# A change to a kernel

A Trainium2 kernel in raw Bass. Each change is traced through the code before it is run; then its result is given, and at the end why.

## The inputs

From the reference program:

~~~python
kernel_name = 'mk_gnn_resnorm_d2_gnn_r8_460da1'
~~~

The reference program's inputs, by name, type and shape:

~~~text
x: float32 [12500, 64]
src: int32 [400000]
dst: int32 [400000]
edge_attr_3: float32 [400000, 3]
L0_gnn_g: float32 [64, 192]
L0_gnn_mu: float32 [3, 3]
L0_gnn_sigma: float32 [3, 3]
L0_gnn_root_w: float32 [64, 64]
L0_gnn_bias: float32 [64]
L1_gnn_W_self1: float32 [64, 64]
L1_gnn_W_neigh1: float32 [64, 64]
L1_gnn_b1: float32 [64]
L1_gnn_W_self2: float32 [64, 64]
L1_gnn_W_neigh2: float32 [64, 64]
L1_gnn_b2: float32 [64]
~~~

## The kernel

This version passes the check below. Parts that the changes do not touch are left out, as marked.

~~~python
from contextlib import ExitStack
import concourse.bass as bass
# ... lines 3 to 8 stand in the diff
P = 128
D = 64
K = 3
A = 3
TN = 125
LN_EPS = 1e-5
SIGMA_EPS = 1e-14
def gnn_kernel(nc, x, src, dst, attr, g, mu, sigma, root_w, bias, w_self1, w_neigh1, b1,
               w_self2, w_neigh2, b2, out):
    N = x.shape[0]
    E = src.shape[0]
    NT = N // TN
    NB = E // P
    CH = 125
    BC = NB // CH
    SB = 5
    NS = BC // SB
# ... lines 26 to 33 stand in the diff
            return ctx.enter_context(nc.sbuf_tensor(name, shape, dt))
        def ps(name, shape):
# ... lines 36 to 57 stand in the diff
        pidx = sb("pidx", [P, 1])
        ident = sb("ident", [P, P])
        later = sb("later", [P, P])
        tile_base = sb("tile_base", [P, NT])
        span = sb("span", [P, 2])
        spi = sb("spi", [P, 2], I32)
        sq_t = sb("sq_t", [P, 2])
# ... lines 65 to 72 stand in the diff
        w2 = sb("w2", [P, D])
        rcount = sb("rcount", [P, NT])
# ... lines 75 to 80 stand in the diff
        s_src = sem("s_src")
        s_attr = sem("s_attr")
        s_const = sem("s_const")
# ... lines 84 to 90 stand in the diff
        s_wt = sem("s_wt")
        s_wp = sem("s_wp")
# ... lines 93 to 126 stand in the diff
            last = 2 * D if n == 0 else 0
            def group(c, s, i):
                if n:
                    own = 0 if n == 1 else 2 * D
                    act.wait_ge(passes[n]["done"], 1)
                    act.wait_ge(e["tr"], c + 1)
                    act.copy(cat[0:TN, s, :, 0:D],
                             acc[0:TN, bass.ds(c * GT, GT), own:own + D]).then_inc(e["cata"], 1)
                act.wait_ge(e["tr"], c + 3)
# ... lines 136 to 142 left out
            if n == 0:
                act.wait_ge(e["finv"], 1)
                act.activation(f[:, :, 2 * D:3 * D], f[:, :, 0:D], ACT.Silu).then_inc(e["fina"], 1)
            if n != 1:
                act.wait_ge(e["finv"], 2)
                act.activation(f[:, :, D:2 * D], f[:, :, 0:D], ACT.Square).then_inc(e["fina"], 1)
                act.wait_ge(e["finv"], 3)
                act.activation(stat[0:TN, 2, :], stat[0:TN, 1, :], ACT.Sqrt, bias=eps_t[0:TN, :],
                               scale=1.0 / D).then_inc(e["fina"], 1)
        def epilogue_dve(dve, n, link):
            e, m = epis[n], passes[n]
# ... lines 154 to 160 stand in the diff
                dve.wait_ge(e["tr"], c + 1)
                if n == 0:
                    nc.vector.tensor_tensor(cat[0:TN, s, :, 0:K * D], acc[0:TN, bass.ds(c * GT, GT), 0:K * D],
                                            rc[:, :, None].broadcast_to([TN, GT, K * D]), ALU.mult).then_inc(e["catv"], 1)
                    dve.wait_ge(e["tr"], c + 3)
                    nc.vector.tensor_copy(catT[:, s, 1], ptr[s][1][:, 0:GT * TN].rearrange("p (t q) -> p t q", t=GT)).then_inc(e["evv"], 1)
                else:
                    nc.vector.tensor_tensor(cat[0:TN, s, :, D:2 * D], acc[0:TN, bass.ds(c * GT, GT), D:2 * D],
                                            rc[:, :, None].broadcast_to([TN, GT, D]), ALU.mult).then_inc(e["catv"], 1)
# ... lines 170 to 179 left out
                nc.vector.tensor_scalar(c, c, 0.0, None, ALU.max).then_inc(e["fin"], 1)
# ... lines 181 to 184 left out
                nc.vector.tensor_tensor(a, a, b, ALU.add).then_inc(e["finv"], 1)
                dve.wait_ge(e["fina"], 1)
                link(nc.vector.tensor_tensor(a, b, c, ALU.add))
            else:
                link(nc.vector.tensor_tensor(a, a, b, ALU.add))
                dve.sem_inc(e["finv"], 1)
            link(nc.vector.tensor_reduce(stat[0:TN, 0, :], a, AX_X, ALU.add))
            link(nc.vector.tensor_scalar(stat[0:TN, 0, :], stat[0:TN, 0, :], 1.0 / D, None, ALU.mult))
            nc.vector.tensor_tensor(a, a, stat[0:TN, 0, :, None].broadcast_to([TN, NT, D]), ALU.subtract).then_inc(e["finv"], 1)
            dve.wait_ge(e["fina"], 2 if n == 0 else 1)
            dve.wait_ge(e["finv"], 2)
            nc.vector.tensor_reduce(stat[0:TN, 1, :], b, AX_X, ALU.add).then_inc(e["finv"], 1)
# ... lines 197 to 202 stand in the diff
            sp.dma_start(dst_nat.bitcast(I32), nat(dst)).then_inc(s_load, 16)
            sp.dma_start(attr_nat.rearrange("p e a -> p (e a)"),
                         attr.rearrange("(q e) a -> q (e a)", q=CH)).then_inc(s_attr, 16)
            sp.dma_start(src_nat.bitcast(I32), nat(src)).then_inc(s_src, 16)
            for h in range(2):
                sp.dma_start(w0[h * D:(h + 1) * D, 0, :], g[:, h * D:(h + 1) * D]).then_inc(s_wt, 16)
            sp.dma_start(w0[0:D, 1, :], g[:, 2 * D:3 * D]).then_inc(s_wt, 16)
            sp.dma_start(w0[D:P, 1, :], root_w).then_inc(s_wt, 16)
# ... lines 211 to 216 stand in the diff
                sp.wait_ge(e["tr"], c + 1)
                sp.wait_ge(e["keep"], c + 1)
                sp.dma_start(cat[0:TN, s, :, 3 * D:4 * D],
                             xg[:, bass.ds(c * GT, GT), :]).then_inc(e[f"x{s}"], 16)
# ... lines 221 to 228 stand in the diff
        @block.gpsimd
        def _(pool):
            nc.gpsimd.iota(iota[:], pattern=[[1, P]], base=0, channel_multiplier=0,
                           allow_small_or_imprecise_dtypes=True).then_inc(s_const, 1)
            nc.gpsimd.iota(pidx[:], pattern=[[1, 1]], base=0, channel_multiplier=1,
# ... lines 234 to 254 stand in the diff
            act.dma_start(musig[:, 1, :], sigma.rearrange("k a -> (k a)").partition_broadcast(P)).then_inc(s_pre, 16)
            for j, b in enumerate((bias, b1, b2)):
                act.dma_start(bias_t[:, j, :], b.partition_broadcast(P)).then_inc(s_wt, 16)
            act.wait_ge(s_attr, 16)
            act.wait_ge(s_v, 1)
            for j in range(K * A):
                if j:
                    act.wait_ge(s_sq, 2 * j)
                act.activation(sq_nat, attr_nat[:, :, j % A], ACT.Square,
# ... lines 264 to 318 stand in the diff
                def group(c, s, i):
                    if n:
                        pe.wait_ge(e["cata"], c + 1)
                    else:
                        pe.wait_ge(e[f"x{s}"], 16 * (i + 1))
                    pe.wait_ge(e["catv"], c + 1)
                    for h in range(len(weights)):
                        for t in range(GT):
                            mm = pe.transpose(ptr[s][h][:, t * TN:(t + 1) * TN],
# ... lines 328 to 333 left out
                    for t in range(GT):
                        for h in range(len(weights)):
                            mm = pe.matmul(pout[s][0:TN, t * D:(t + 1) * D], catT[:, s, h, t, :], weights[h],
# ... lines 337 to 340 left out
        def _(dve):
            chain = [0]
            def link(ins):
                chain[0] += 1
                ins.then_inc(s_v, 1)
                dve.wait_ge(s_v, chain[0])
# ... lines 347 to 351 left out
            dve.wait_ge(s_const, 3)
            nc.vector.tensor_scalar(consts[:, 2, :], consts[:, 1, :], SIGMA_EPS, -2.0, ALU.add, ALU.mult)
            nc.vector.memset(eps_t[:], LN_EPS)
            link(nc.vector.tensor_scalar(ident[:], iota[:], pidx[:, 0:1], None, ALU.is_equal))
            nc.vector.reciprocal(consts[:, 3, :], consts[:, 2, :])
            link(nc.vector.tensor_scalar(later[:], iota[:], pidx[:, 0:1], None, ALU.is_gt))
            dve.wait_ge(s_load, 16)
# ... lines 359 to 364 stand in the diff
                if a == 0:
                    nc.vector.tensor_scalar(w_nat[:, k, :], sq_nat, consts[0:CH, 3, j:j + 1], None,
                                            ALU.mult).then_inc(s_sq, 1)
# ... lines 368 to 373 stand in the diff
            link(nc.vector.tensor_scalar(sq_t[0:CH], span[0:CH], 1.0 / TN, None, ALU.mult))
            link(nc.vector.tensor_copy(spi[0:CH], sq_t[0:CH]))
            link(nc.vector.tensor_copy(sq_t[0:CH], spi[0:CH]))
            for _ in range(1):
                link(nc.vector.scalar_tensor_tensor(fix[0:CH], sq_t[0:CH], float(TN), span[0:CH], ALU.mult, ALU.is_gt))
# ... lines 379 to 382 left out
            link(nc.vector.tensor_copy(win[0:CH, 0:1], sq_t[0:CH, 0:1]))
            link(nc.vector.tensor_tensor(win[0:CH, 1:2], sq_t[0:CH, 1:2], sq_t[0:CH, 0:1], ALU.subtract))
            nc.vector.tensor_scalar(win[0:CH, 1:2], win[0:CH, 1:2], 1.0, None, ALU.add).then_inc(s_wp, 1)
            for n, (f, k, m) in enumerate(evs):
# ... lines 387 to 424 stand in the diff
                        for t in range(NS):
                            nc.vector.tensor_tensor(
                                onehot[:, t, :, 0:TN],
# ... lines 428 to 445 stand in the diff
def kernel(**inputs):
    import numpy as np
    import concourse.bacc as bacc
    from concourse.bass_utils import run_bass_kernel_spmd
    nc = bacc.Bacc("TRN2", target_bir_lowering=False, num_devices=1)
    arrays, args = {}, []
    for name in _INS:
        a = np.ascontiguousarray(inputs[name])
        arrays[f"in_{name}"] = a
        args.append(nc.dram_tensor(f"in_{name}", a.shape, mybir.dt.from_np(a.dtype), kind="ExternalInput").ap())
    shape = arrays["in_x"].shape
    args.append(nc.dram_tensor("out", shape, F32, kind="ExternalOutput").ap())
# ... lines 458 to 460 left out
~~~

## The check

Each version is built for the chip and then run in the instruction-level simulator with its race detector on. The run must end, and the outputs must be finite and agree with the reference within bounds. A version can fail by a data race, a semaphore race, a deadlock, NaN or inf, wrong values, a read of memory that it has not written, or a refusal by the build. The simulator fills memory that was never written with NaN and refuses most reads of bytes that still belong to an earlier tile.

## Change 1, to the kernel above

~~~diff
--- before.py
+++ after.py
@@ -3,6 +3,9 @@
 from concourse import mybir
 F32 = mybir.dt.float32
 I32 = mybir.dt.int32
+I16 = mybir.dt.int16
+F16 = mybir.dt.float16
+BF16 = mybir.dt.bfloat16
 ALU = mybir.AluOpType
 ACT = mybir.ActivationFunctionType
 AX_X = mybir.AxisListType.X
@@ -26,8 +29,29 @@
     GT = 4
     NG = NT // GT
     assert NT * TN == N and NB * P == E and CH * BC == NB and NS * SB == BC and NG * GT == NT
+    PC = 50
+    PB = PC * BC
+    PAD = 3
+    GN = 5
+    TG = TN // GN
+    PAIRS = CH // 2
+    GP = 21
+    NGT = TN * GP
+    SQ = N // TN
+    CW = SQ * GN
+    KEY = 512
+    EXACT = 2048
+    SAFE = EXACT // (2 * P)
+    HALF = SQ // 2
+    MOST = 60
+    STORED = MOST + -(-2 * PAIRS // TG)
+    LP = (CH - PC) // 2
+    assert CW <= KEY and NGT >= PAIRS * (TG * NT // PAIRS + 2) and (LP + 1) * 2 > CH - PC
     AW = K * D + 1
     table1 = nc.dram_tensor("table_x1", [N, D], F32).ap()
+    w_dram = nc.dram_tensor("edge_weights", [P, K, NB], F32).ap()
+    group_dram = nc.dram_tensor("group_table", [2, NGT], I32).ap()
+    counts = nc.dram_tensor("counts", [STORED, TN, SQ, P], F16).ap()
     table2 = nc.dram_tensor("table_h", [N, D], F32).ap()
     with ExitStack() as ctx:
         def sb(name, shape, dt=F32):
@@ -36,22 +60,50 @@
             return ctx.enter_context(nc.psum_tensor(name, shape, F32))
         def sem(name):
             return ctx.enter_context(nc.semaphore(name))
-        src_col = sb("src_col", [P, NB], I32)
-        dst_col = sb("dst_col", [P, NB])
-        w_col = sb("w_col", [P, K, NB])
+        src_col = sb("src_col", [P, NB], I16)
+        dst_col = sb("dst_col", [P, NB], I16)
+        w_now = sb("w_now", [P, 2, K, BC])
+        key_col = sb("key_col", [P, PB + PAD])
+        sp_col = sb("sp_col", [P, PB + PAD])
         acc = sb("acc", [P, NT, AW])
         gath = sb("gath", [P, 2, BC, D])
-        wgath = sb("wgath", [P, BC, AW])
+        wide = sb("wide", [P, SQ * K * D // 2])
+        wgath = wide[:, 0:BC * AW].rearrange("p (b a) -> p b a", b=BC)
+        w_col = wide[:, 0:K * NB].rearrange("p (k b) -> p k b", k=K)
+        split = wide[:].bitcast(BF16).rearrange("p (s k d) -> p s k d", s=SQ, k=K)
+        tile_a = sb("tile_a", [P, SQ, P], F16)
+        cell_oh = sb("cell_oh", [P, 2, KEY], F16)
+        sp_oh = sb("sp_oh", [P, 2, P], F16)
+        iota_h = sb("iota_h", [P, KEY], F16)
+        zero_h = sb("zero_h", [P, P], F16)
+        key_base = sb("key_base", [P, 1])
+        group_first = sb("group_first", [P, GP + 1])
+        below = sb("below", [P, GP + 1])
+        gtab = sb("gtab", [P, 3, GP])
+        gtab_i = sb("gtab_i", [P, 2, GP], I32)
+        cell_max = sb("cell_max", [P, 2])
+        bad_col = sb("bad_col", [P, 1])
+        row = sb("row", [1, 3, P])
+        num = sb("num", [1, 8])
+        num_i = sb("num_i", [1, 8], I32)
+        dense_sum = sb("dense_sum", [P, D])
         onehot = sb("onehot", [P, NS, SB, P])
         idx = sb("idx", [P, 2, BC], I32)
         local = sb("local", [P, BC])
         acc_flat = acc[:].rearrange("p t a -> p (t a)")
         attr_nat = acc_flat[0:CH, 0:A * BC * P].rearrange("p (e a) -> p e a", a=A)
         w_nat = acc_flat[0:CH, A * BC * P:2 * A * BC * P].rearrange("p (k e) -> p k e", k=K)
-        dst_nat = wgath[:].rearrange("p b a -> p (b a)")[0:CH, 0:BC * P]
-        src_nat = gath[:].rearrange("p s b d -> p (s b d)")[0:CH, 0:BC * P]
+        ab = tile_a[:].rearrange("p s d -> p (s d)").bitcast(F32)
+        dst_nat = ab[0:CH, 0:BC * P]
+        src_nat = ab[0:CH, BC * P:2 * BC * P]
         sq_nat = onehot[:].rearrange("p n b c -> p (n b c)")[0:CH, 0:BC * P]
-        assert 2 * A * BC * P <= NT * AW and BC * P <= BC * AW
+        t_nat = [wide[0:CH, j * BC * P:(j + 1) * BC * P] for j in range(3)]
+        gflat = gath[:].rearrange("p s b d -> p (s b d)")
+        first_dst = gflat[0:TN, 0:PB]
+        unused = gflat[0:TN, BC * P // 2:BC * P // 2 + PB]
+        group_tab = acc[TN:TN + 1].rearrange("o t a -> o (t a)")[:, 0:2 * NGT].bitcast(I32) \
+            .rearrange("o (j g) -> o j g", j=2)
+        assert 2 * A * BC * P <= NT * AW and PB <= BC * P // 2
         musig = sb("musig", [P, 2, K * A])
         consts = sb("consts", [P, 4, K * A])
         iota = sb("iota", [P, P])
@@ -65,8 +117,9 @@
         fix = sb("fix", [P, 2])
         win = sb("win", [P, 2])
         win_tab = sb("win_tab", [1, 3, P], I32)
-        cat = sb("cat", [P, 2, GT, 2 * P])
-        catT = sb("catT", [P, 2, 2, GT, TN])
+        cat = wide[:, 0:2 * GT * 2 * P].rearrange("p (s t c) -> p s t c", s=2, t=GT)
+        catT = onehot[:].rearrange("p n b c -> p (n b c)")[:, 0:4 * GT * TN] \
+            .rearrange("p (s h t q) -> p s h t q", s=2, h=2, t=GT)
         bias_t = sb("bias_t", [P, 3, D])
         w0 = sb("w0", [P, 2, D])
         w1 = sb("w1", [P, D])
@@ -75,6 +128,7 @@
         stat = sb("stat", [P, 4, NT])
         eps_t = sb("eps_t", [P, 1])
         sums = ps("sums", [P, 512])
+        cells = ps("cells", [P, 512])
         ptr = [[ps(f"ptr{s}{h}", [P, 512]) for h in range(2)] for s in range(2)]
         pout = [ps(f"pout{s}", [P, 512]) for s in range(2)]
         s_load = sem("s_load")
@@ -84,7 +138,21 @@
         s_pre = sem("s_pre")
         s_sq = sem("s_sq")
         s_wexp = sem("s_wexp")
-        s_nat = [sem(f"s_nat{f}") for f in range(5)]
+        s_nat = [sem(f"s_nat{f}") for f in range(7)]
+        s_wdram = sem("s_wdram")
+        s_first = sem("s_first")
+        s_gdram = sem("s_gdram")
+        s_gtab = sem("s_gtab")
+        s_base = sem("s_base")
+        s_cready = sem("s_cready")
+        s_cused = sem("s_cused")
+        s_cells = sem("s_cells")
+        s_evac = sem("s_evac")
+        s_aout = sem("s_aout")
+        s_cmax = sem("s_cmax")
+        s_start = sem("s_start")
+        s_flag = sem("s_flag")
+        s_high = sem("s_high")
         s_tr = sem("s_tr")
         s_evv = sem("s_evv")
         s_eva = sem("s_eva")
@@ -93,34 +161,47 @@
         s_tab = sem("s_tab")
         s_v = sem("s_v")
         s_table = sem("s_table")
-        passes = []
-        for p in range(3):
-            passes.append({k: sem(f"s{p}_{k}") for k in (
-                "idx", "gath0", "gath1", "gfree", "wg", "local", "oh", "ohused", "added", "done")})
-        epis = []
-        for p in range(3):
-            epis.append({k: sem(f"e{p}_{k}") for k in (
-                "x0", "x1", "cata", "catv", "tr", "eva", "evv", "mm", "z", "keep", "fin", "finv", "fina", "seq")})
+        common = ("idx", "gath0", "gath1", "gfree", "local", "oh", "ohused", "added")
+        sage = ("done", "a0", "a1", "afree0", "afree1", "dense", "split", "splitv")
+        passes = [{k: sem(f"s{p}_{k}") for k in common + more} for p, more in enumerate((
+            ("wg", "w0", "w1", "done"), sage, sage, (), ()))]
+        common = ("catv", "tr", "eva", "mm", "z", "fin")
+        epis = [{k: sem(f"e{p}_{k}") for k in common + more} for p, more in enumerate((
+            ("x0", "x1", "evv", "keep", "finv", "fina"), ("cata",), ("cata", "finv", "fina")))]
         s_out = sem("s_out")
         s_tick = sem("s_tick")
+        s_tickv = sem("s_tickv")
         block = ctx.enter_context(nc.Block())
-        FIELDS = 5
+        FIELDS = 7
         EV = [(k, min(4, BC - k)) for k in range(0, BC, 4)]
         evs = [(f, k, m) for f in range(FIELDS) for k, m in EV]
-        nats = [src_nat, dst_nat] + [w_nat[:, k, :] for k in range(K)]
-        cols = [src_col[:], dst_col[:]] + [w_col[:, k, :] for k in range(K)]
+        nats = [src_nat, dst_nat, t_nat[2][0:PC], t_nat[0][0:PC]] + [w_nat[:, k, :] for k in range(K)]
+        cols = [src_col[:], dst_col[:], key_col[:, 0:PB], sp_col[:, 0:PB]] + [w_col[:, k, :] for k in range(K)]
+        firsts = [pout[0], pout[1], cells]
         banks = [ptr[0][0], ptr[0][1], ptr[1][0], ptr[1][1]]
-        def pairs(eng, n, body):
+        def pairs(eng, n, body, after=None):
             with eng.Fori(0, n // 2, 1) as i:
                 body(i * 2, 0, i)
                 body(i * 2 + 1, 1, i)
+                if after:
+                    after()
             if n % 2:
                 body(n - 1, 0, n // 2)
+        def counter(eng, name):
+            r = eng.alloc_register(name)
+            eng.reg_mov(r, 0)
+            return r
+        def within(v, lo, hi, why):
+            return nc.s_assert_within(v, lo, hi, skip_runtime_bounds_check_because=why)
+        def number(eng, j, lo, hi):
+            return eng.value_load(num_i[0:1, j:j + 1], min_val=lo, max_val=hi)
+        T_N, Q2, Q3, BAD = range(4)
         tables = [x, table1, table2]
         def evacuate(eng, n, f, k, m, done):
             eng.wait_ge(s_tr, n + 1)
             o = cols[f].rearrange("p (q k) -> p k q", k=BC)[:, k:k + m, :]
-            i = banks[n % 4][:, 0:m * CH].rearrange("p (k q) -> p k q", k=m)
+            nq = nats[f].shape[0]
+            i = banks[n % 4][:, 0:m * nq].rearrange("p (k q) -> p k q", k=m)
             (eng.copy if eng is nc.scalar else eng.tensor_copy)(o, i).then_inc(done, 1)
         def epilogue_act(act, n):
             e = epis[n]
@@ -154,7 +235,7 @@
             if n == 0:
                 link(nc.vector.tensor_scalar(rcount[0:TN, :], acc[0:TN, :, K * D], 1.0, None, ALU.max))
                 link(nc.vector.reciprocal(rcount[0:TN, :], rcount[0:TN, :]))
-            for free in ("tr", "z", "keep"):
+            for free in ("tr", "z", "keep")[:3 if n == 0 else 2]:
                 dve.sem_inc(e[free], 2)
             def group(c, s, i):
                 rc = rcount[0:TN, bass.ds(c * GT, GT)]
@@ -197,6 +278,36 @@
             dve.wait_ge(e["fina"], 3 if n == 0 else 2)
             link(nc.vector.reciprocal(stat[0:TN, 3, :], stat[0:TN, 2, :]))
             nc.vector.tensor_tensor(a, a, stat[0:TN, 3, :, None].broadcast_to([TN, NT, D]), ALU.mult).then_inc(e["fin"], 1)
+        def load_counts(sp, m):
+            sp.wait_ge(s_flag, 2)
+            with sp.If(number(sp, BAD, 0, 1) < 1):
+                sp.wait_ge(m["split"], 1)
+                n = number(sp, T_N, 1, MOST)
+                with sp.Fori(0, n, 1) as t:
+                    for h in range(2):
+                        sp.wait_ge(m[f"afree{h}"], t + 1)
+                        sp.dma_start(tile_a[0:TN, h * HALF:(h + 1) * HALF, :],
+                                     counts[bass.ds(t, 1), :, h * HALF:(h + 1) * HALF, :]
+                                     .rearrange("o p s d -> (o p) s d")).then_inc(m[f"a{h}"], 16)
+        def split_act(act, n):
+            m = passes[n + 1]
+            feat = (acc[0:TN, :, 0:D], acc[0:TN, :, 2 * D:3 * D])[n]
+            rest = acc[0:TN, :, D:2 * D]
+            act.wait_ge(epis[n]["fin"], 1)
+            act.sem_inc(m["split"], 1)
+            for k in range(K):
+                if k:
+                    act.wait_ge(m["splitv"], k)
+                act.copy(split[0:TN, :, k, :], feat if k == 0 else rest).then_inc(m["split"], 1)
+        def split_dve(n, link):
+            m, e = passes[n], nc.vector
+            feat = (acc[0:TN, :, 0:D], acc[0:TN, :, 2 * D:3 * D])[n - 1]
+            rest = acc[0:TN, :, D:2 * D]
+            for k in range(K - 1):
+                e.wait_ge(m["split"], k + 2)
+                e.tensor_tensor(rest, feat if k == 0 else rest, split[0:TN, :, k, :], ALU.subtract).then_inc(m["splitv"], 1)
+                e.wait_ge(m["splitv"], k + 1)
+            e.wait_ge(m["split"], K + 1)
         @block.sync
         def _(sp):
             nat = lambda a: a.rearrange("(q e) -> q e", q=CH)
@@ -211,6 +322,19 @@
             for t, a, b in ((w1, w_self1, w_neigh1), (w2, w_self2, w_neigh2)):
                 sp.dma_start(t[0:D, :], a).then_inc(s_wt, 16)
                 sp.dma_start(t[D:P, :], b).then_inc(s_wt, 16)
+            sp.wait_ge(s_evv, (len(evs) + 1) // 2)
+            sp.wait_ge(s_eva, len(evs) // 2)
+            sp.dma_start(w_dram, w_col).then_inc(s_wdram, 16)
+            sp.wait_ge(s_gtab, 1)
+            for j in range(2):
+                sp.dma_start(group_dram[j].rearrange("(q g) -> q g", q=TN), gtab_i[0:TN, j, :]).then_inc(s_gdram, 16)
+            sp.wait_ge(s_gdram, 32)
+            sp.dma_start(group_tab, group_dram.rearrange("(o j) g -> o j g", o=1)).then_inc(s_gdram, 16)
+            sp.wait_ge(s_wdram, 16)
+            def load_w(c, s, i):
+                sp.wait_ge(passes[0]["gfree"], c + 1)
+                sp.dma_start(w_now[:, s], w_dram[:, :, bass.ds(c * BC, BC)]).then_inc(passes[0][f"w{s}"], 16)
+            pairs(sp, CH, load_w)
             xg = x.rearrange("(t p) d -> p t d", p=TN)
             e = epis[0]
             def load_x(c, s, i):
@@ -221,8 +345,10 @@
             pairs(sp, NG, load_x)
             sp.wait_ge(epis[0]["fin"], 1)
             sp.dma_start(table1.rearrange("(t p) d -> p t d", p=TN), acc[0:TN, :, 0:D]).then_inc(s_table, 16)
+            load_counts(sp, passes[1])
             sp.wait_ge(epis[1]["fin"], 1)
             sp.dma_start(table2.rearrange("(t p) d -> p t d", p=TN), acc[0:TN, :, 2 * D:3 * D]).then_inc(s_table, 16)
+            load_counts(sp, passes[2])
             sp.wait_ge(epis[2]["fin"], 1)
             sp.dma_start(out.rearrange("(t p) d -> p t d", p=TN), acc[0:TN, :, 0:D]).then_inc(s_out, 16)
             sp.wait_ge(s_out, 16)
@@ -234,21 +360,29 @@
                            allow_small_or_imprecise_dtypes=True).then_inc(s_const, 1)
             nc.gpsimd.iota(tile_base[:], pattern=[[TN, NT]], base=0, channel_multiplier=0,
                            allow_small_or_imprecise_dtypes=True).then_inc(s_const, 1)
-            pool.wait_ge(s_const, 3)
-            for n, m in enumerate(passes):
-                if n:
-                    pool.wait_ge(s_table, 16 * n)
+            nc.gpsimd.iota(group_first[0:TN, :], pattern=[[GN, GP + 1]], base=0, channel_multiplier=GN * GP,
+                           allow_small_or_imprecise_dtypes=True).then_inc(s_const, 1)
+            nc.gpsimd.iota(iota_h[:], pattern=[[1, KEY]], base=0, channel_multiplier=0,
+                           allow_small_or_imprecise_dtypes=True).then_inc(s_const, 1)
+            def gather_chunks(m, n, first, many):
                 def gather(c, s, i):
+                    pool.wait_ge(m["gfree"], c + 1)
+                    pool.sem_inc(s_tick, 1)
+                    nc.gpsimd.tensor_copy(idx[:, s, :], src_col[:, bass.ds((c + first) * BC, BC)]).then_inc(m["idx"], 1)
                     pool.wait_ge(m["idx"], c + 1)
-                    pool.sem_inc(s_tick, 1)
-                    pool.wait_ge(m["gfree"], c + 1)
                     pool.sem_inc(s_tick, 1)
                     for b in range(BC):
                         pool.indirect_dma_start(
                             out=gath[:, s, b, :], out_offset=None, in_=tables[n],
                             in_offset=bass.IndirectOffsetOnAxis(ap=idx[:, s, b:b + 1], axis=0),
                         ).then_inc(m[f"gath{s}"], 16)
-                pairs(pool, CH, gather)
+                pairs(pool, many, gather)
+            gather_chunks(passes[0], 0, 0, CH)
+            for n in (1, 2):
+                pool.wait_ge(s_table, 16 * n)
+                with pool.If(number(pool, BAD, 0, 1) > 0):
+                    gather_chunks(passes[2 + n], n, 0, PC)
+                gather_chunks(passes[n], n, PC, CH - PC)
         @block.scalar
         def _(act):
             act.dma_start(musig[:, 0, :], mu.rearrange("k a -> (k a)").partition_broadcast(P)).then_inc(s_pre, 16)
@@ -264,55 +398,140 @@
                                bias=consts[0:CH, 0, j:j + 1]).then_inc(s_sq, 1)
             act.wait_ge(s_sq, 2 * K * A)
             for k in range(K):
-                act.activation(w_nat[:, k, :], w_nat[:, k, :], ACT.Exp).then_inc(s_nat[2 + k], 1)
+                act.activation(w_nat[:, k, :], w_nat[:, k, :], ACT.Exp).then_inc(s_nat[4 + k], 1)
             for n, (f, k, m) in enumerate(evs):
                 if n % 2:
                     evacuate(act, n, f, k, m, s_eva)
             act.wait_ge(s_evv, (len(evs) + 1) // 2)
             act.wait_ge(s_eva, len(evs) // 2)
-            for n, m in enumerate(passes):
-                def copy_idx(c, s, i):
-                    act.wait_ge(m["gfree"], c + 1)
-                    act.copy(idx[:, s, :], src_col[:, bass.ds(c * BC, BC)]).then_inc(m["idx"], 1)
-                pairs(act, CH, copy_idx)
+            act.wait_ge(s_start, 1)
+            column, tile_no, group_no = (counter(act, x) for x in ("column", "tile_no", "group_no"))
+            def store_groups():
+                q2 = number(act, Q2, 1, NGT // PAIRS)
+                with act.Fori(0, q2, 1):
+                    g = within(act.snap(group_no), 0, NGT, "as many groups as PAIRS * q2")
+                    j = within(act.snap(column), 0, TN - GN, "cleared at the end of a tile")
+                    act.wait_ge(s_cells, g + 1)
+                    act.copy(tile_a[0:TN, :, bass.ds(j, GN)],
+                             cells[0:TN, 0:CW].rearrange("p (s j) -> p s j", j=GN)).then_inc(s_evac, 1)
+                    act.reg_add(group_no, group_no, 1)
+                    act.reg_add(column, column, GN)
+                    with act.If(j >= TN - GN):
+                        t = within(act.snap(tile_no), 0, STORED - 1, "as many tiles as groups / TG")
+                        act.wait_ge(s_evac, g + 2)
+                        act.dma_start(counts[bass.ds(t, 1)].rearrange("o p s d -> (o p) s d"),
+                                      tile_a[0:TN]).then_inc(s_aout, 16)
+                        act.wait_ge(s_aout, t * 16 + 16)
+                        act.reg_mov(column, 0)
+                        act.reg_add(tile_no, tile_no, 1)
+            with act.Fori(0, PAIRS, 1):
+                store_groups()
+            for n in range(3):
                 epilogue_act(act, n)
+                if n < 2:
+                    split_act(act, n)
         @block.tensor
         def _(pe):
             pe.wait_ge(s_v, 4)
+            pe.wait_ge(s_nat[1], 1)
+            for k in range(BC):
+                t = pe.matmul(firsts[k // 10][0:TN, k % 10 * PC:(k % 10 + 1) * PC],
+                              dst_nat[0:PC, k * P:k * P + 1].broadcast_to([PC, TN]), ident[0:PC, 0:PC],
+                              start=True, stop=True)
+            t.then_inc(s_first, 1)
             for n, (f, k, m) in enumerate(evs):
                 if k == 0:
                     pe.wait_ge(s_nat[f], 1)
                 if n >= 4:
                     pe.wait_ge(s_eva if n % 2 else s_evv, (n - 4) // 2 + 1)
                 for j in range(m):
-                    t = pe.transpose(banks[n % 4][:, j * CH:(j + 1) * CH],
-                                     nats[f][:, (k + j) * P:(k + j + 1) * P], ident[0:CH, 0:CH])
+                    nq = nats[f].shape[0]
+                    t = pe.transpose(banks[n % 4][:, j * nq:(j + 1) * nq],
+                                     nats[f][:, (k + j) * P:(k + j + 1) * P], ident[0:nq, 0:nq])
                 t.then_inc(s_tr, 1)
             pe.wait_ge(s_wp, 1)
-            for j, (c, r) in enumerate(((0, ident), (1, ident), (1, later))):
-                t = pe.matmul(sums[0:1, j * P:j * P + CH], win[0:CH, c:c + 1], r[0:CH, 0:CH], start=True, stop=True)
+            for o, c, r in ((sums[0:1, 0:P], win[0:CH, 0:1], ident), (sums[0:1, P:2 * P], win[0:CH, 1:2], ident),
+                            (sums[0:1, 2 * P:3 * P], win[0:CH, 1:2], later), (sums[0:1, 3 * P:4 * P], sq_t[0:CH, 1:2], ident),
+                            (cells[0:1, 0:P], span[0:CH, 0:1], ident), (cells[0:1, P:2 * P], span[0:CH, 1:2], ident),
+                            (cells[0:1, 2 * P:3 * P], bad_col[0:CH, :], ident)):
+                t = pe.matmul(o[:, 0:CH], c, r[0:CH, 0:CH], start=True, stop=True)
             t.then_inc(s_wp, 1)
             pe.wait_ge(s_tab, 1)
-            for n, m in enumerate(passes):
+            windows, adds, pair_no, group_no, tile_no = (
+                counter(pe, x) for x in ("pe_windows", "pe_adds", "pe_pairs", "pe_groups", "pe_tiles"))
+            def sum_chunks(m, n, first, number_of, after=None):
                 width = AW if n == 0 else D
+                pe.reg_mov(windows, 0)
+                pe.reg_mov(adds, 0)
                 def chunk(c, s, i):
-                    many = pe.value_load(win_tab[0:1, 1, bass.ds(c, 1)], min_val=1, max_val=NT)
-                    before = pe.value_load(win_tab[0:1, 2, bass.ds(c, 1)], min_val=0, max_val=NT * CH)
-                    with pe.Fori(0, many, 1) as w:
-                        k = before + w
+                    many = pe.value_load(win_tab[0:1, 1, bass.ds(c + first, 1)], min_val=1, max_val=NT)
+                    with pe.Fori(0, many, 1):
+                        w = within(pe.snap(windows), 0, NT * CH, "windows so far")
                         if n:
                             pe.wait_ge(m[f"gath{s}"], 16 * BC * (i + 1))
-                        pe.wait_ge(m["added"], k + 1)
+                        pe.wait_ge(m["added"], within(pe.snap(adds), 0, NT * CH, "sums so far") + 1)
                         for t in range(NS):
                             if n == 0:
                                 pe.wait_ge(m["wg"], c * NS + t + 1)
-                            pe.wait_ge(m["oh"], k * NS + t + 1)
+                            pe.wait_ge(m["oh"], w * NS + t + 1)
                             for b in range(SB):
                                 moving = wgath[:, t * SB + b, :] if n == 0 else gath[:, s, t * SB + b, :]
                                 mm = pe.matmul(sums[0:TN, 0:width], onehot[:, t, b, 0:TN], moving,
                                                start=(t == 0 and b == 0), stop=(t == NS - 1 and b == SB - 1))
                             mm.then_inc(m["ohused"], 1)
-                pairs(pe, CH, chunk)
+                        pe.reg_add(windows, windows, 1)
+                        pe.reg_add(adds, adds, 1)
+                pairs(pe, number_of, chunk, after)
+            pe.wait_ge(s_gdram, 48)
+            pe.wait_ge(s_start, 1)
+            def count_groups():
+                q2 = number(pe, Q2, 1, NGT // PAIRS)
+                with pe.Fori(0, q2, 1):
+                    g = within(pe.snap(group_no), 0, NGT - 1, "as many groups as PAIRS * q2")
+                    n2 = pe.value_load(group_tab[0:1, 1, bass.ds(g, 1)], min_val=1, max_val=PB)
+                    pe.wait_ge(s_evac, g + 1)
+                    pe.wait_ge(s_cready, within(pe.snap(pair_no), 0, PB + NGT, "pairs so far") * 4 + 2)
+                    pe.matmul(cells[0:TN, 0:CW], zero_h[:, 0:TN], iota_h[:, 0:CW], start=True, stop=False)
+                    with pe.Fori(0, n2, 1):
+                        k = within(pe.snap(pair_no), 0, PB + NGT, "pairs so far")
+                        for u in range(2):
+                            pe.wait_ge(s_cready, k * 4 + 2 * u + 2)
+                            pe.matmul(cells[0:TN, 0:CW], sp_oh[:, u, 0:TN], cell_oh[:, u, 0:CW],
+                                      start=False, stop=False).then_inc(s_cused, 1)
+                        pe.reg_add(pair_no, pair_no, 1)
+                    pe.matmul(cells[0:TN, 0:CW], zero_h[:, 0:TN], iota_h[:, 0:CW],
+                              start=False, stop=True).then_inc(s_cells, 1)
+                    pe.reg_add(group_no, group_no, 1)
+            for n in range(3):
+                m = passes[n]
+                def dense_tiles():
+                    q3 = number(pe, Q3, 1, NT // LP + 2)
+                    tiles = number(pe, T_N, 0, MOST)
+                    with pe.Fori(0, q3, 1):
+                        t = within(pe.snap(tile_no), 0, NT, "tiles so far")
+                        with pe.If(t < tiles):
+                            pe.wait_ge(m["split"], 4)
+                            pe.wait_ge(m["added"], within(pe.snap(adds), 0, NT * CH, "sums so far") + 1)
+                            for h in range(2):
+                                pe.wait_ge(m[f"a{h}"], t * 16 + 16)
+                                for q in range(HALF * h, HALF * h + HALF):
+                                    mm = pe.matmul(cells[:, 0:K * D], tile_a[0:TN, q, :], split[0:TN, q, :, :],
+                                                   start=(q == 0), stop=(q == SQ - 1))
+                                mm.then_inc(m[f"afree{h}"], 1)
+                            pe.reg_add(adds, adds, 1)
+                            pe.reg_add(tile_no, tile_no, 1)
+                if n == 0:
+                    sum_chunks(m, n, 0, CH, count_groups)
+                    pe.wait_ge(m["done"], 1)
+                    pe.wait_ge(s_evac, within(pe.snap(group_no), 0, NGT, "groups so far") + 1)
+                    pe.matmul(cells[0:1, 0:TN], cell_max[0:TN, 0:1], ident[0:TN, 0:TN],
+                              start=True, stop=True).then_inc(s_high, 1)
+                else:
+                    pe.wait_ge(s_flag, 2)
+                    with pe.If(number(pe, BAD, 0, 1) > 0):
+                        sum_chunks(passes[2 + n], n, 0, PC)
+                    pe.reg_mov(tile_no, 0)
+                    sum_chunks(m, n, PC, CH - PC, dense_tiles)
                 e = epis[n]
                 pe.wait_ge(s_wt, 16 * 11)
                 weights = [[w0[:, 0, :], w0[:, 1, :]], [w1[:]], [w2[:]]][n]
@@ -359,6 +578,24 @@
             nc.vector.tensor_copy(dst_nat, dst_nat.bitcast(I32)).then_inc(s_nat[1], 1)
             dve.wait_ge(s_src, 16)
             nc.vector.tensor_copy(src_nat, src_nat.bitcast(I32)).then_inc(s_nat[0], 1)
+            d0, d1, d2 = (t[0:PC] for t in t_nat)
+            whole = d1.bitcast(I16)[:, 0:BC * P]
+            dve.wait_ge(s_nat[1], 1)
+            dve.wait_ge(s_nat[0], 1)
+            v, w = dst_nat[0:PC], src_nat[0:PC]
+            link(nc.vector.tensor_scalar(whole, v, 0.25, 1.0 / GN, ALU.add, ALU.mult))
+            link(nc.vector.scalar_tensor_tensor(d0, whole, -float(GN), v, ALU.mult, ALU.add))
+            link(nc.vector.tensor_scalar(d0, d0, 0.0, None, ALU.is_lt))
+            link(nc.vector.tensor_tensor(d2, whole, d0, ALU.subtract))
+            link(nc.vector.scalar_tensor_tensor(d2, d2, float(KEY - GN), v, ALU.mult, ALU.add))
+            link(nc.vector.tensor_scalar(whole, w, 0.25, 1.0 / TN, ALU.add, ALU.mult))
+            link(nc.vector.scalar_tensor_tensor(d0, whole, -float(TN), w, ALU.mult, ALU.add))
+            link(nc.vector.scalar_tensor_tensor(d2, whole, float(GN), d2, ALU.mult, ALU.add))
+            link(nc.vector.tensor_scalar(d1, d0, 0.0, None, ALU.is_lt))
+            link(nc.vector.scalar_tensor_tensor(d2, d1, -float(GN), d2, ALU.mult, ALU.add))
+            link(nc.vector.scalar_tensor_tensor(d0, d1, float(TN), d0, ALU.mult, ALU.add))
+            for f in (2, 3):
+                dve.sem_inc(s_nat[f], 1)
             for j in range(K * A):
                 k, a = divmod(j, A)
                 dve.wait_ge(s_sq, 2 * j + 1)
@@ -368,6 +605,25 @@
                 else:
                     nc.vector.scalar_tensor_tensor(w_nat[:, k, :], sq_nat, consts[0:CH, 3, j:j + 1],
                                                    w_nat[:, k, :], ALU.mult, ALU.add).then_inc(s_sq, 1)
+            dve.wait_ge(s_sq, 2 * K * A)
+            fall = sq_nat[:, 0:BC * P - 1]
+            link(nc.vector.tensor_tensor(fall, dst_nat[:, 0:BC * P - 1], dst_nat[:, 1:BC * P], ALU.is_gt))
+            link(nc.vector.tensor_reduce(bad_col[0:CH], fall, AX_X, ALU.max))
+            dve.wait_ge(s_first, 1)
+            for j in range(0, BC, 10):
+                c = min(10, BC - j) * PC
+                nc.vector.tensor_copy(first_dst[:, j * PC:j * PC + c], firsts[j // 10][0:TN, 0:c])
+            dve.wait_ge(s_const, 5)
+            link(nc.vector.memset(gtab[:], 0.0))
+            for j in range(GP + 1):
+                link(nc.vector.tensor_scalar(unused, first_dst, group_first[0:TN, j:j + 1], None, ALU.is_lt,
+                                             ALU.add, accum_out=below[0:TN, j:j + 1]))
+            link(nc.vector.tensor_scalar(below[0:TN, :], below[0:TN, :], -1.0, 0.0, ALU.add, ALU.max))
+            lo_b, hi_b = below[0:TN, 0:GP], below[0:TN, 1:GP + 1]
+            link(nc.vector.tensor_tensor(gtab[0:TN, 1, :], hi_b, lo_b, ALU.subtract))
+            link(nc.vector.tensor_scalar(gtab[0:TN, 1, :], gtab[0:TN, 1, :], 0.5, 1.1, ALU.mult, ALU.add))
+            link(nc.vector.tensor_copy(gtab_i[0:TN, 0, :], lo_b))
+            nc.vector.tensor_copy(gtab_i[0:TN, 1, :], gtab[0:TN, 1, :]).then_inc(s_gtab, 1)
             dve.wait_ge(s_nat[1], 1)
             nc.vector.tensor_reduce(span[0:CH, 0:1], dst_nat, AX_X, ALU.min)
             link(nc.vector.tensor_reduce(span[0:CH, 1:2], dst_nat, AX_X, ALU.max))
@@ -387,38 +643,95 @@
                 if n % 2 == 0:
                     evacuate(dve, n, f, k, m, s_evv)
             dve.wait_ge(s_wp, 2)
-            nc.vector.tensor_copy(win_tab[0:1, :, 0:CH], sums[0:1, 0:3 * P].rearrange("o (j c) -> o j c", j=3)[:, :, 0:CH]).then_inc(s_tab, 1)
+            link(nc.vector.tensor_copy(win_tab[0:1, :, 0:CH],
+                                       sums[0:1, 0:3 * P].rearrange("o (j c) -> o j c", j=3)[:, :, 0:CH]))
+            link(nc.vector.tensor_copy(row[0:1, :, 0:CH],
+                                       cells[0:1, 0:3 * P].rearrange("o (j c) -> o j c", j=3)[:, :, 0:CH]))
+            link(nc.vector.tensor_reduce(num[0:1, 4:5], sums[0:1, 3 * P:3 * P + PC], AX_X, ALU.max))
+            link(nc.vector.tensor_scalar(num[0:1, 0:1], num[0:1, 4:5], 1.0, None, ALU.add))
+            link(nc.vector.tensor_scalar(num[0:1, 7:8], num[0:1, 0:1], float(MOST), None, ALU.is_gt))
+            link(nc.vector.tensor_scalar(num[0:1, 0:1], num[0:1, 0:1], float(MOST), None, ALU.min))
+            link(nc.vector.tensor_scalar(num[0:1, 1:2], num[0:1, 0:1], float(TG) / PAIRS, 1.3, ALU.mult, ALU.add))
+            link(nc.vector.tensor_scalar(num[0:1, 2:3], num[0:1, 0:1], 1.0 / LP, 1.3, ALU.mult, ALU.add))
+            link(nc.vector.tensor_tensor(row[0:1, 0, 0:CH - 1], row[0:1, 1, 0:CH - 1], row[0:1, 0, 1:CH], ALU.is_gt))
+            link(nc.vector.tensor_reduce(num[0:1, 5:6], row[0:1, 0, 0:CH - 1], AX_X, ALU.max))
+            link(nc.vector.tensor_reduce(num[0:1, 6:7], row[0:1, 2, 0:CH], AX_X, ALU.max))
+            link(nc.vector.tensor_tensor(num[0:1, 3:4], num[0:1, 5:6], num[0:1, 6:7], ALU.max))
+            link(nc.vector.tensor_tensor(num[0:1, 3:4], num[0:1, 3:4], num[0:1, 7:8], ALU.max))
+            link(nc.vector.tensor_copy(num_i[0:1, 0:3], num[0:1, 0:3]))
+            nc.vector.tensor_copy(num_i[0:1, 3:4], num[0:1, 3:4]).then_inc(s_tab, 1)
             dve.wait_ge(s_tab, 1)
             dve.wait_ge(s_evv, (len(evs) + 1) // 2)
             dve.wait_ge(s_eva, len(evs) // 2)
-            for n, m in enumerate(passes):
+            nc.vector.memset(key_col[:, PB:PB + PAD], -1.0)
+            nc.vector.memset(sp_col[:, PB:PB + PAD], 0.0)
+            nc.vector.memset(tile_a[:, :, TN:P], 0.0)
+            nc.vector.memset(zero_h[:], 0.0)
+            nc.vector.memset(key_base[:], 0.0)
+            link(nc.vector.memset(cell_max[:], 0.0))
+            dve.sem_inc(s_start, 1)
+            dve.sem_inc(s_evac, 1)
+            dve.sem_inc(s_cused, 2)
+            dve.sem_inc(s_base, 1)
+            dve.sem_inc(s_cmax, 1)
+            dve.wait_ge(s_gdram, 48)
+            dve.wait_ge(s_wdram, 16)
+            adds, windows, pair_no, group_no, tile_no, high_no = (
+                counter(dve, x) for x in ("adds", "windows", "pairs", "groups", "tiles", "high"))
+            def one_hots():
+                q2 = number(dve, Q2, 1, NGT // PAIRS)
+                with dve.Fori(0, q2, 1):
+                    g = within(dve.snap(group_no), 0, NGT - 1, "as many groups as PAIRS * q2")
+                    b0 = dve.value_load(group_tab[0:1, 0, bass.ds(g, 1)], min_val=0, max_val=PB - 1)
+                    n2 = dve.value_load(group_tab[0:1, 1, bass.ds(g, 1)], min_val=1, max_val=PB)
+                    with dve.Fori(0, n2, 1) as j:
+                        dve.wait_ge(s_base, g + 1)
+                        k = within(dve.snap(pair_no), 0, PB + NGT, "pairs so far")
+                        for u in range(2):
+                            b = within(b0 + j * 2 + u, 0, PB + PAD - 1, "the last block of a group, and two more")
+                            dve.wait_ge(s_cused, k * 2 + u + 1)
+                            nc.vector.tensor_scalar(sp_oh[:, u, 0:TN], iota_h[:, 0:TN], sp_col[:, bass.ds(b, 1)],
+                                                    None, ALU.is_equal).then_inc(s_cready, 1)
+                            nc.vector.tensor_scalar(cell_oh[:, u, 0:CW], iota_h[:, 0:CW], key_base[:],
+                                                    key_col[:, bass.ds(b, 1)], ALU.add, ALU.is_equal).then_inc(s_cready, 1)
+                        dve.reg_add(pair_no, pair_no, 1)
+                    with dve.If(n2 > SAFE):
+                        h = within(dve.snap(high_no), 0, NGT, "at most one to a group") * 2
+                        dve.wait_ge(s_evac, g + 2)
+                        dve.wait_ge(s_cmax, h + 1)
+                        nc.vector.tensor_reduce(cell_max[0:TN, 1:2], cells[0:TN, 0:CW], AX_X, ALU.max).then_inc(s_cmax, 1)
+                        dve.wait_ge(s_cmax, h + 2)
+                        nc.vector.tensor_tensor(cell_max[0:TN, 0:1], cell_max[0:TN, 0:1], cell_max[0:TN, 1:2],
+                                                ALU.max).then_inc(s_cmax, 1)
+                        dve.reg_add(high_no, high_no, 1)
+                    dve.wait_ge(s_cready, within(dve.snap(pair_no), 0, PB + NGT, "pairs so far") * 4)
+                    nc.vector.tensor_scalar(key_base[:], key_base[:], float(KEY), None, ALU.add).then_inc(s_base, 1)
+                    dve.reg_add(group_no, group_no, 1)
+            def add_chunks(m, n, first, number_of, after=None):
                 lo, width = (0, AW) if n == 0 else (D, D)
-                if n == 0:
-                    nc.vector.memset(wgath[:, :, K * D:AW], 1.0)
-                for _ in range(2):
-                    dve.sem_inc(m["gfree"], 1)
-                nc.vector.memset(acc[0:TN, :, lo:lo + width], 0.0).then_inc(m["added"], 1)
+                dve.reg_mov(windows, 0)
+                dve.reg_mov(adds, 0)
+                dve.sem_inc(m["gfree"], 2)
+                dve.sem_inc(m["added"], 1)
                 def chunk(c, s, i):
-                    first = dve.value_load(win_tab[0:1, 0, bass.ds(c, 1)], min_val=0, max_val=NT - 1)
-                    many = dve.value_load(win_tab[0:1, 1, bass.ds(c, 1)], min_val=1, max_val=NT)
-                    before = dve.value_load(win_tab[0:1, 2, bass.ds(c, 1)], min_val=0, max_val=NT * CH)
+                    tile0 = dve.value_load(win_tab[0:1, 0, bass.ds(c + first, 1)], min_val=0, max_val=NT - 1)
+                    many = dve.value_load(win_tab[0:1, 1, bass.ds(c + first, 1)], min_val=1, max_val=NT)
                     if n == 0:
+                        dve.wait_ge(m[f"w{s}"], 16 * (i + 1))
                         dve.wait_ge(m[f"gath{s}"], 16 * BC * (i + 1))
                         for t in range(NS):
                             sl = slice(t * SB, (t + 1) * SB)
-                            w = w_col[:, :, bass.ds(c * BC + t * SB, SB)].rearrange("p k b -> p b k")
-                            wg = nc.vector.tensor_tensor(
+                            w = w_now[:, s, :, sl].rearrange("p k b -> p b k")
+                            nc.vector.tensor_tensor(
                                 wgath[:, sl, 0:K * D].rearrange("p b (k d) -> p b k d", k=K),
                                 gath[:, s, sl, :][:, :, None, :].broadcast_to([P, SB, K, D]),
-                                w[:, :, :, None].broadcast_to([P, SB, K, D]), ALU.mult)
-                            wg.then_inc(m["wg"], 1)
-                        dve.wait_ge(m["wg"], NS * (c + 1))
+                                w[:, :, :, None].broadcast_to([P, SB, K, D]), ALU.mult).then_inc(m["wg"], 1)
+                        dve.wait_ge(m["wg"], c * NS + NS)
                         dve.sem_inc(m["gfree"], 1)
                     with dve.Fori(0, many, 1) as w:
-                        k = before + w
-                        tile = nc.s_assert_within(first + w, 0, NT - 1,
-                                                  skip_runtime_bounds_check_because="first + many <= NT")
-                        nc.vector.tensor_scalar(local[:], dst_col[:, bass.ds(c * BC, BC)],
+                        k = within(dve.snap(windows), 0, NT * CH, "windows so far")
+                        tile = within(tile0 + w, 0, NT - 1, "tile0 + many <= NT")
+                        nc.vector.tensor_scalar(local[:], dst_col[:, bass.ds((c + first) * BC, BC)],
                                                 tile_base[:, bass.ds(tile, 1)], None,
                                                 ALU.subtract).then_inc(m["local"], 1)
                         dve.wait_ge(m["local"], k + 1)
@@ -428,18 +741,62 @@
                                 iota[:, None, 0:TN].broadcast_to([P, SB, TN]),
                                 local[:, t * SB:(t + 1) * SB, None].broadcast_to([P, SB, TN]),
                                 ALU.is_equal).then_inc(m["oh"], 1)
-                        dve.wait_ge(m["ohused"], NS * (k + 1))
-                        dve.wait_ge(m["added"], k + 1)
+                        dve.wait_ge(m["ohused"], k * NS + NS)
+                        dve.wait_ge(m["added"], within(dve.snap(adds), 0, NT * CH, "sums so far") + 1)
                         a = acc[0:TN, bass.ds(tile, 1), lo:lo + width].rearrange("p t d -> p (t d)")
                         nc.vector.tensor_tensor(a, sums[0:TN, 0:width], a, ALU.add).then_inc(m["added"], 1)
+                        dve.reg_add(windows, windows, 1)
+                        dve.reg_add(adds, adds, 1)
                     if n:
-                        dve.wait_ge(m["added"], before + many + 1)
+                        dve.wait_ge(m["ohused"], within(dve.snap(windows), 0, NT * CH, "windows so far") * NS)
                         dve.sem_inc(m["gfree"], 1)
-                pairs(dve, CH, chunk)
-                total = dve.value_load(win_tab[0:1, 2, CH - 1:CH], min_val=0, max_val=NT * CH) + \
-                    dve.value_load(win_tab[0:1, 1, CH - 1:CH], min_val=1, max_val=NT)
-                dve.wait_ge(m["added"], total + 1)
+                pairs(dve, number_of, chunk, after)
+                dve.wait_ge(m["added"], within(dve.snap(adds), 0, NT * CH, "sums so far") + 1)
+                dve.sem_inc(s_tickv, 1)
+            for n in range(3):
+                m = passes[n]
+                def dense_adds():
+                    q3 = number(dve, Q3, 1, NT // LP + 2)
+                    tiles = number(dve, T_N, 0, MOST)
+                    with dve.Fori(0, q3, 1):
+                        t = within(dve.snap(tile_no), 0, NT, "tiles so far")
+                        with dve.If(t < tiles):
+                            tile = within(t, 0, NT - 1, "below tiles")
+                            dve.wait_ge(m["afree1"], t + 2)
+                            dve.wait_ge(m["added"], within(dve.snap(adds), 0, NT * CH, "sums so far") + 1)
+                            nc.vector.tensor_reduce(dense_sum[0:TN, :],
+                                                    cells[0:TN, 0:K * D].rearrange("p (k d) -> p d k", k=K),
+                                                    AX_X, ALU.add).then_inc(m["dense"], 1)
+                            dve.wait_ge(m["dense"], t + 1)
+                            a = acc[0:TN, bass.ds(tile, 1), D:2 * D].rearrange("p t d -> p (t d)")
+                            nc.vector.tensor_tensor(a, a, dense_sum[0:TN, :], ALU.add).then_inc(m["added"], 1)
+                            dve.reg_add(adds, adds, 1)
+                            dve.reg_add(tile_no, tile_no, 1)
+                if n == 0:
+                    link(nc.vector.memset(wgath[:, :, K * D:AW], 1.0))
+                    link(nc.vector.memset(acc[0:TN, :, :], 0.0))
+                    add_chunks(m, n, 0, CH, one_hots)
+                else:
+                    split_dve(n, link)
+                    link(nc.vector.memset(acc[0:TN, :, D:2 * D], 0.0))
+                    for h in range(2):
+                        dve.sem_inc(m[f"afree{h}"], 1)
+                    with dve.If(number(dve, BAD, 0, 1) > 0):
+                        add_chunks(passes[2 + n], n, 0, PC)
+                    dve.reg_mov(tile_no, 0)
+                    add_chunks(m, n, PC, CH - PC, dense_adds)
                 dve.sem_inc(m["done"], 1)
+                if n == 0:
+                    dve.wait_ge(s_high, 1)
+                    link(nc.vector.tensor_reduce(num[0:1, 5:6], cells[0:1, 0:TN], AX_X, ALU.max))
+                    link(nc.vector.scalar_tensor_tensor(num[0:1, 3:4], num[0:1, 5:6], float(EXACT), num[0:1, 3:4],
+                                                        ALU.is_gt, ALU.max))
+                    link(nc.vector.tensor_scalar(num[0:1, 6:7], num[0:1, 3:4], -1.0, 1.0, ALU.mult, ALU.add))
+                    link(nc.vector.tensor_tensor(num[0:1, 0:1], num[0:1, 0:1], num[0:1, 6:7], ALU.mult))
+                    nc.vector.tensor_copy(num_i[0:1, 0:1], num[0:1, 0:1]).then_inc(s_flag, 1)
+                    dve.wait_ge(s_flag, 1)
+                    link(nc.vector.tensor_copy(num_i[0:1, 3:4], num[0:1, 3:4]))
+                    dve.sem_inc(s_flag, 1)
                 epilogue_dve(dve, n, link)
 _INS = ["x", "src", "dst", "edge_attr_3", "L0_gnn_g", "L0_gnn_mu", "L0_gnn_sigma", "L0_gnn_root_w", "L0_gnn_bias",
         "L1_gnn_W_self1", "L1_gnn_W_neigh1", "L1_gnn_b1", "L1_gnn_W_self2", "L1_gnn_W_neigh2", "L1_gnn_b2"]
~~~

### Trace

1. The diff in order.
   - Constants, plus DRAM `w_dram`, `group_dram`, `counts`.
   - `src_col`/`dst_col` become I16. `wide` backs `wgath`, `w_col`, `split`, `cat`, `t_nat`; `tile_a` backs `dst_nat`, `src_nat`; `catT` moves into `onehot`; `group_tab` is row TN of `acc`.
   - PSUM gains `cells`. Semaphores are added and regrouped.
   - SP stores and reloads weights and group table, and reloads counts. Pool copies `idx` itself. ACT stores count tiles and makes splits.
   - PE builds counts and runs dense products. DVE builds keys, group table, one-hots, flags and dense adds.

2. Shapes. The asserts tie NT to BC; NT=80 and BC=20 fit, and are taken as the sample. `ab` needs 2·2560=5120 words and `tile_a` holds 80·128/2=5120. `t_nat` needs 7680 and `wide` has 7680; `w_col` is 7500; `split` is 15360 bf16, also 7680 words. `catT` is 2000 of 2560. SBUF comes to about 166 KB, below 208 KiB. PSUM is `sums`, `cells`, four `ptr`, two `pout`: eight banks. The semaphores visible number roughly 130; the core has 256, of which some are reserved.

3. Could `w_col` evacuation destroy the keys in `wide`? Field 4 is the first to write `w_col`, after its own `s_tr`. PE issued all field 2 and 3 transposes earlier, and matmuls complete in program order by the Trainium skill's page "TensorE: Matmul & The Clock Gate". Closed.

4. Key arithmetic. For v=9, (9.25)/5=1.85; rounding gives 2, `d0`=-1, the flag restores group 1, and `d2`=507+9=516=512+4. Truncation gives 1 directly. `whole` aliases `d1`, but its last reader is linked before `d1` is written. The source part adds 5 per source tile, so a key within a group is below 400. Values near one million are exact in fp32.

5. Does the group table miss a block? `below`-1 gives the last block starting before each boundary. With hi-lo=1, 0.5+1.1=1.6 becomes 1 or 2 pairs, each covering both blocks; hi-lo=3 gives 2.6, hence at least 4 blocks. The largest read under rounding is hi+2=1001, inside the 1003 columns; the padding holds -1 and 0 from memsets before `s_start`. Extra blocks carry other group keys and match nothing.

6. The table's path: `s_gtab` 1, two DMAs to 32, a wait, the reload to 48; PE and DVE wait 48 before loading. The row is partition 125 of `acc`, while attribute data, memsets and features use 0 to 124. The Trainium skill does not say that a register load has a partition limit.

7. Count building. DVE seeds `s_cused` with 2. At k=0 it waits 1 and 2, at k=1 it waits 3 for slot 0, so the earlier slot 0 matmul is done. PE waits `s_cready` 2 and 4, then 6 and 8, matching two writes per slot. `key_base` changes only after `s_cready >= pair_no*4`; the next use waits `s_base >= g+1`. This agrees for a middle group and for the last.

8. Can PE overwrite `cells` while DVE reduces it in `If(n2 > SAFE)`? `s_evac` g+2 alone would let PE go on. The opening zero matmul, however, also waits for the next pair's `s_cready`, which DVE issues only after `wait_ge(s_cmax, h + 2)`. The same `s_evac` wait keeps DVE out of the bank while ACT reads it. Closed.

9. Is `s_start` given too early, before `s_evac`'s seed? ACT cannot increment `s_evac` before `s_cells` 1, and PE cannot produce that before `s_evac` 1, which only DVE's seed supplies. No mixed increment can meet that wait.

10. Tiles. 25 groups of 5 columns fill 125; at j=120 ACT waits its own copy, `s_evac >= g+2`, stores, waits `t*16+16`, and resets. T_N=32 gives Q2 14 (12.9+1.3=14.2), 868 groups, 34 tiles. T_N=60 gives at most 1612 groups, 64 tiles, under STORED=65. Columns 125 to 127 are zeroed beforehand and are stored too. The three engines call their group routine 62 times each.

11. `counts` reload: SP waits `split` 1, which ACT gives after every `s_aout` wait. `num_i[0:1]` and `num_i[3:4]` are rewritten, but their readers on the other engines wait `s_flag` 2 or sit behind `s_table`; Q2 and Q3 are not rewritten.

12. Split. ACT writes part 0; DVE subtracts at `split` 2; ACT writes part 1 after `splitv` 1; DVE subtracts at 3; part 2 follows `splitv` 2, and DVE waits 4 before clearing D:2D. `feat` is untouched. The epilogue's `cat` in `wide` is finished, since ACT waits `fin`.

13. Dense loop. `afree` seeded 1, so SP's t=0 passes; PE waits 16; after each half `afree` is 2. DVE waits t+2=2, reduces, adds, increments `added`. PE's next `cells` write waits `adds+1`, so the read is over. For t=1 the numbers are 2, 32, 3. T_N=32 gives Q3 2, and 37 calls make 74 trips, the surplus skipped by `t < tiles` on both engines. A BAD graph sets T_N to 0 on all sides. The 80 matmuls form one group in `cells`, other groups using `sums`.

14. Gather. The Pool copy into `idx` waits `gfree` c+1; c=2 needs 3, given after chunk 0's gathers were awaited by DVE or, in later passes, by PE through `ohused`. `w_now` obeys the same count. `wgath`'s ones are written after `s_wdram` 16 and no chunk write reaches column 192. `onehot` is free for `catT` because PE finished its reads before the epilogue transposes.

15. Operands. GpSimd touches no PSUM. `below` uses an accumulator output with fp32 scalars. The fp16 by bf16 product and the zero-step stationary operand are not forbidden by anything the skill states, which leaves a small build risk. Counts up to 2048 are exact in fp16, a larger maximum sets BAD, and three bf16 parts keep the features near fp32.

16. Nothing found fails. The riskiest access is DVE's `cell_max` read of `cells` against the next group's matmul; it is closed by the `s_cready` wait in front of the zero matmul. What remains are legality doubts and unprinted lines, so the forecast is a pass.

Verdict before the run: it passes the check (chance of passing: 77 in 100).

### Result

The version passed the check.

## Why change 1 passed

A near version failed with a data race:

~~~text
PsumBankConflict: PSUM bank conflict (core 0): DVE READ(cells) and the earlier Activation READ(cells) both use PSUM bank 1, partitions 0-31, and nothing orders them: the earlier instruction is Activation instruction #42 and engine DVE is only synchronized with Activation instructions through #41.
Prior Instruction I-1548 : ACT TensorCopy out=[dt.float16@tile_a_set:R[Activation_tmp_1551][[12800, 125], [128, 100], [1, 5]]] in=[dt.float32@cells_set:[[512, 125], [1, 500]]]  update:S[s_evac]++1
[cut]
~~~

From that version to this one:

~~~diff
--- before.py
+++ after.py
@@ -698,5 +698,5 @@
                     with dve.If(n2 > SAFE):
                         h = within(dve.snap(high_no), 0, NGT, "at most one to a group") * 2
-                        dve.wait_ge(s_cells, g + 1)
+                        dve.wait_ge(s_evac, g + 2)
                         dve.wait_ge(s_cmax, h + 1)
                         nc.vector.tensor_reduce(cell_max[0:TN, 1:2], cells[0:TN, 0:CW], AX_X, ALU.max).then_inc(s_cmax, 1)
~~~

`cells` has two readers per group: ACT's `act.copy(tile_a[0:TN, :, bass.ds(j, GN)], ...)` and, inside `If(n2 > SAFE)`, DVE's `tensor_reduce` into `cell_max`. The near version held DVE with `dve.wait_ge(s_cells, g + 1)`, the same count that releases ACT's copy. It ordered each reader behind PE but not the readers against each other, so the message reports DVE READ and Activation READ of `cells` in bank 1 with "nothing orders them".

This version waits `s_evac >= g + 2`. DVE seeds `s_evac` with 1, and ACT's copy of group g raises it to g+2, on the copy itself. For g=0 the wait is 2, met only when that copy is complete.

The opposite side also holds. PE's zero matmul for the next group waits for that group's first two `s_cready` counts. DVE produces them only after `dve.wait_ge(s_cmax, h + 2)`, so the reduce has finished before PE writes or ACT copies again.

The rule that two engines may not access one bank and quadrant at once, reads against reads included, stands in the Trainium skill's page "PSUM — Partial Sum Buffer" and in the message. The waits come from the code.

The trace in hindsight. The forecast was right, and step 8 decided it: "keeps DVE out of the bank while ACT reads it" names the protection whose absence failed. It did not work out g+2 from the seed.

The message prints `[12800, 125]`, `[128, 100]` and 500 cells, so SQ=NT=100 and CW=500. Step 2's "7680 words" for `wide` is 9600, its "15360 bf16" for `split` is 19200, and "5120" for `tile_a` is 6400. Step 4's "below 400" is below 500, still under 512. Step 13's "80 matmuls" is 100.

Step 2's 166 KB rested on a guessed sample. With BC=25, the largest that fits `ab`, the total is near 204,000 bytes, below about 212,800. Step 5's 1001 and 1003 rest on the same sample; with BC=25 they would be 1251 and 1253, and the read still fits.

The pass settles step 15's doubts for build and simulator only; chip behaviour is not run.

To carry over. When two engines read one PSUM bank and quadrant after the same producer, check that one reader waits for a count that is met only when the other reader's access is complete, seed included, and that the next write waits for both.
